# A change to a kernel

A Trainium2 kernel in raw Bass. Each change is traced through the code before it is run; then its result is given, and at the end why.

## The inputs

From the reference program:

~~~python
kernel_name = 'mk_adaln_d2_jaxref_r8_f68f57'
~~~

The reference program's inputs, by name, type and shape:

~~~text
L0_attn_hidden_states: float32 [2, 1024, 128]
L0_attn_Wq: float32 [1024, 128]
L0_attn_Wk: float32 [256, 128]
L0_attn_Wv: float32 [256, 128]
L0_attn_Wo: float32 [128, 1024]
L0_ffn_gate_w: float32 [32, 128]
L0_ffn_w1: float32 [32, 128, 96]
L0_ffn_w3: float32 [32, 128, 96]
L0_ffn_w2: float32 [32, 96, 128]
L0_ffn_e_bias: float32 [32]
L0_c: float32 [2, 128]
L0_wmod: float32 [128, 768]
L1_attn_W_q: float32 [128, 128]
L1_attn_b_q: float32 [128]
L1_attn_W_k: float32 [128, 128]
L1_attn_b_k: float32 [128]
L1_attn_W_v: float32 [128, 128]
L1_attn_b_v: float32 [128]
L1_attn_W_o: float32 [128, 128]
L1_attn_b_o: float32 [128]
L1_ffn_ln1_w: float32 [128]
L1_ffn_ln2_w: float32 [128]
L1_ffn_Wq: float32 [128, 128]
L1_ffn_bq: float32 [128]
L1_ffn_Wk: float32 [128, 32]
L1_ffn_bk: float32 [32]
L1_ffn_Wv: float32 [128, 32]
L1_ffn_bv: float32 [32]
L1_ffn_qn_w: float32 [8]
L1_ffn_kn_w: float32 [8]
L1_ffn_Wg: float32 [8, 8]
L1_ffn_bg: float32 [8]
L1_ffn_Wo: float32 [128, 128]
L1_ffn_bo: float32 [128]
L1_ffn_Wr: float32 [128, 8]
L1_ffn_br: float32 [8]
L1_ffn_W1: float32 [8, 128, 512]
L1_ffn_b1: float32 [8, 512]
L1_ffn_W2: float32 [8, 256, 128]
L1_ffn_b2: float32 [8, 128]
L1_c: float32 [2, 128]
L1_wmod: float32 [128, 768]
~~~

## The kernel

This version passes the check below. Parts that the changes do not touch are left out, as marked.

~~~python
from contextlib import ExitStack
import numpy as np
import concourse.bass as bass
from concourse import mybir
F32 = mybir.dt.float32
F32R = mybir.dt.float32r
BF16 = mybir.dt.bfloat16
U32 = mybir.dt.uint32
ALU = mybir.AluOpType
ACT = mybir.ActivationFunctionType
AX = mybir.AxisListType.X
P = 128
B, S, D = 2, 1024, 128
T = B * S
NT = T // P
NC = T // 512
TPB = S // P
CPB = S // 512
NH, NKV = 16, 4
REP = NH // NKV
MASKED = -1e30
LN_EPS, RMS_EPS = 1e-5, 1e-6
class Core:
    pass
def column(ap, n, inner):
    return ap.unsqueeze(2).broadcast_to((P, n, inner))
# ... lines 27 to 29 left out
        for ch in range(qt // 4 + 1):
# ... lines 31 to 35 left out
def stage_load(nc, k, a):
    with ExitStack() as c:
        sem = lambda n: c.enter_context(nc.semaphore(n))
        sb = lambda n, s, d=F32: c.enter_context(nc.sbuf_tensor(n, s, d))
        loaded, silu_done, mod_done, chain, masks_ready = (sem("ld_loaded"), sem("ld_silu"), sem("ld_mod"),
# ... lines 41 to 59 left out
        with nc.Block() as block:
            @block.sync
            def _(sp):
                for dst, src in first:
                    sp.dma_start(dst, src).then_inc(loaded, 16)
                for dst, src in later:
                    sp.dma_start(dst, src).then_inc(k.params_ld, 16)
                k.n_params = len(later)
            @block.scalar
            def _(act):
                act.wait_ge(loaded, 16 * len(first))
                nc.scalar.activation(sig[:, :, :], cT[:, :, :], ACT.Sigmoid).then_inc(silu_done, 1)
            @block.tensor
            def _(pe):
                pe.wait_ge(chain, 2)
                for layer in range(2):
                    for j in range(6):
                        last = nc.tensor.matmul(k.bank(layer)[:, 2 * j:2 * j + 2], wmod[:, layer, j * D:(j + 1) * D],
                                                cT[:, layer, :], start=True, stop=True)
                last.then_inc(mod_done, 1)
            @block.vector
            def _(dve):
                n = [0]
                def link(ins):
                    n[0] += 1
                    ins.then_inc(chain, 1)
                    dve.wait_ge(chain, n[0])
# ... lines 87 to 106 left out
def stage_norm(nc, k, name, src, dst, centred, eps, scale, shift, weight_tiles=None):
    HT = NT // B
    with ExitStack() as c:
        chain = c.enter_context(nc.semaphore(name + "chain"))
# ... lines 111 to 127 left out
        with nc.Block() as block:
            @block.vector
            def _(dve):
                n = [0]
                def link(ins):
                    n[0] += 1
                    ins.then_inc(chain, 1)
                    dve.wait_ge(chain, n[0])
# ... lines 136 to 141 left out
                for b, t in enumerate(halves):
                    dve.wait_ge(sq_ready, B * r + b + 1)
# ... lines 144 to 146 left out
                for b, t in enumerate(halves):
                    dve.wait_ge(std_ready, B * r + b + 1)
                    link(nc.vector.reciprocal(st[:, 3, t], st[:, 2, t]))
                    nc.vector.tensor_tensor(xc[:, t, :], base[:, t, :], column(st[:, 3, t], HT, D),
                                            ALU.mult).then_inc(xn_ready, 1)
                dve.wait_ge(turned, NC * r + 3)
# ... lines 153 to 163 left out
            def _(act):
                for b, t in enumerate(halves):
                    if centred:
                        act.wait_ge(xc_ready, B * c0 + b + 1)
                    nc.scalar.activation(sq[:, t, :], base[:, t, :], ACT.Square).then_inc(sq_ready, 1)
                for b, t in enumerate(halves):
                    act.wait_ge(var_ready, B * r + b + 1)
                    nc.scalar.activation(st[:, 2, t], st[:, 1, t], ACT.Sqrt).then_inc(std_ready, 1)
                for ch in on_act:
                    b = ch // CPB
                    act.wait_ge(turned, NC * r + ch + 1)
                    if shift is None:
                        ins = nc.scalar.activation(out(ch), k.bank(ch), ACT.Identity, scale=scale(b))
                    else:
                        ins = nc.scalar.activation(out(ch), k.bank(ch), ACT.Identity, bias=shift(b), scale=scale(b))
                    ins.then_inc(out_act, 1)
            @block.tensor
            def _(pe):
                for t in range(NT):
                    if t % HT == 0:
                        pe.wait_ge(xn_ready, B * r + t // HT + 1)
                    ins = nc.tensor.transpose(k.bank(t // 4)[:, (t % 4) * P:(t % 4 + 1) * P], xc[:, t, :], k.ident[:, :])
                    if t % 4 == 3:
                        ins.then_inc(turned, 1)
                if weight_tiles:
                    w, width, store = weight_tiles
                    for t in range(NT):
                        if t % 4 == 0:
                            pe.wait_ge(*scaled(t // 4))
                        if t >= 4:
                            pe.wait_ge(v_stored, tiles_before + t - 3)
                        nc.tensor.matmul(k.bank(4 + t % 4)[:, 0:width], dst[:, t * P:(t + 1) * P], w,
                                         start=True, stop=True).then_inc(v_done, 1)
def stage_turn(nc, k, name, src, dst, add, pre=None):
    with ExitStack() as c:
        sem = lambda n: c.enter_context(nc.semaphore(name + n))
# ... lines 200 to 202 left out
        with nc.Block() as block:
            @block.vector
            def _(dve):
                for ch in range(NC):
                    if pre:
                        pre(dve, ch).then_inc(ready, 1)
                for ch in range(NC):
                    dve.wait_ge(turned, NC * r + ch + 1)
                    o = dst[:, 4 * ch:4 * ch + 4, :]
                    i = k.bank(ch).rearrange("p (t d) -> p t d", t=4)
                    if add:
                        nc.vector.tensor_tensor(o, i, o, ALU.add)
                    else:
                        nc.vector.tensor_copy(o, i)
            @block.tensor
            def _(pe):
                for t in range(NT):
                    if pre and t % 4 == 0:
                        pe.wait_ge(ready, t // 4 + 1)
                    ins = nc.tensor.transpose(k.bank(t // 4)[:, (t % 4) * P:(t % 4 + 1) * P],
                                              src[:, t * P:(t + 1) * P], k.ident[:, :])
                    if t % 4 == 3:
                        ins.then_inc(turned, 1)
def stage_attention64(nc, k, name, hT, wqk, wo, y):
    G = NKV * B
    hd = 64
    scale = float(hd) ** -0.5
    NPROJ = CPB * (1 + REP // 2)
    NMAX = len(max_jobs())
# ... lines 232 to 256 left out
    with ExitStack() as c:
        sem = lambda n: c.enter_context(nc.semaphore(name + n))
# ... lines 259 to 265 left out
        wo_ld, sum_ld, rec_done, rec_st, rec_ld = (sem(n) for n in (
# ... lines 267 to 284 left out
        block = c.enter_context(nc.Block())
        @block.tensor
        def _(pe):
            def fill(kind, i, n, par, group, half):
# ... lines 289 to 312 left out
                else:
                    pe.wait_ge(m_ready, group + 1)
                    nc.tensor.transpose(bank[0:16, 0:P], k.mmax[:, 16 * i:16 * i + 16],
                                        k.ident[:, :]).then_inc(w_full, 1)
# ... lines 317 to 325 left out
            def scores(g, par, half, slot):
                h, kt = divmod(slot, TPB)
# ... lines 328 to 344 left out
            def values(g, par, slot):
                h, kt = divmod(slot, TPB)
# ... lines 347 to 379 left out
        def _(dve):
            def consume(kind, i, n, par, group):
                bank = W(i_of(n))
                n = total(n)
                if kind == "proj":
                    dve.wait_ge(q_hi, NPROJ * group + i + 1)
                    u, ch = divmod(i, CPB)
                    cols = slice(ch * 512, (ch + 1) * 512)
# ... lines 388 to 395 left out
                elif kind == "max":
                    dve.wait_ge(w_full, n + 1)
                    qt, ch, h0, n_h = MAX[i]
                    out = k.mraw[:, ch, :].rearrange("p (h t) -> p h t", t=TPB)[:, h0:h0 + n_h, qt]
# ... lines 400 to 402 left out
                else:
                    dve.wait_ge(w_full, n + 1)
                    ins = nc.vector.tensor_scalar(k.mT[0:16, i, :], bank[0:16, 0:P], -1.0, None, ALU.mult)
                ins.then_inc(w_free, 1)
                if kind == "max" and i == NMAX - 1:
# ... lines 408 to 410 left out
            def take_fin(i, n, b):
                dve.wait_ge(w_full, total(n) + 1)
                yc = y[:, b * S + i * 512:b * S + (i + 1) * 512]
                nc.vector.tensor_tensor(yc, W(i_of(n)), yc, ALU.add).then_inc(w_free, 1)
            def copy_out(g, h, ch):
                dve.wait_ge(pt_free, TPB * (REP * g + h) + 4 * (ch + 1) + PTR)
                dve.wait_ge(on_done, REP * g + h + 1)
                cols = slice(ch * 512, (ch + 1) * 512)
                nc.vector.tensor_copy(k.oU[0:65, h, cols], O[0:65, cols]).then_inc(oU_full, 1)
            def recips(g):
                dve.wait_ge(sum_ld, 16 * g)
                nc.vector.reciprocal(k.rs[:, :], k.sm[:, :]).then_inc(rec_done, 1)
            def normalise(g, h):
# ... lines 424 to 426 left out
                nc.vector.tensor_tensor(o, k.oU[0:hd, h, :], k.rB[0:hd, h * S:(h + 1) * S], ALU.mult)\
                    .then_inc(on_done, 1)
            def step(g, par, half, half1, prep, fin_):
                jobs = plan(prep, fin_)
                for slot in range(NSLOT):
                    if fin_ and slot == 0:
                        recips(g)
                    if fin_ and slot % TPB == NORM_SLOT:
                        normalise(g, slot // TPB)
# ... lines 436 to 440 left out
                    if slot % TPB >= TPB - CPB:
                        copy_out(g, slot // TPB, slot % TPB - (TPB - CPB))
# ... lines 443 to 458 left out
        def _(act):
            def round_high(i, n, par, group):
# ... lines 461 to 464 left out
                cols = slice(ch * 512, (ch + 1) * 512)
                if u == 0:
                    ins = nc.scalar.copy(k.kH[par][:, cols], W(i_of(n)))
                else:
                    for i in range(2):
                        ins = nc.scalar.copy(k.qA[par][0:hd, 2 * (u - 1) + i, cols], W(i_of(n))[i * hd:(i + 1) * hd, :])
                ins.then_inc(q_hi, 1)
            def step(g, par, half, half1, prep, fin_):
                jobs = plan(prep, fin_)
                for slot in range(NSLOT):
                    kt = slot % TPB
                    act.wait_ge(s_full, NSLOT * g + slot + 1)
                    act.wait_ge(pt_free, NSLOT * g + slot + 1)
                    nc.scalar.activation(k.PT[:, slot % PTR, kt * P:S], score_banks(slot)[:, kt * P:S], ACT.Exp,
                                         scale=scale).then_inc(p_full, 1)
                    for kind, i, n in jobs[slot]:
                        if kind == "proj":
# ... lines 482 to 484 left out
            for kind, i, n in sum(plan(True, False), []):
                if kind == "proj":
# ... lines 487 to 489 left out
        def _(pool):
            def prep_v(group, par, kv):
# ... lines 492 to 494 left out
                nc.gpsimd.tensor_copy(k.Vg[par][:, :, 0:hd], k.V[:, par * TPB:(par + 1) * TPB,
# ... lines 496 to 504 left out
            def spread(g):
                pool.wait_ge(rec_done, g)
# ... lines 507 to 546 left out
                sp.wait_ge(w_free, base(g) + LAST_FIN + 3)
                load_wo(half - 1 if par == 1 else half)
            load(0, 0, 0)
            rows(0, NPREP - 1)
            load(1, 1, 0)
            load_wo(0)
            rows(1, base(0) + NPREP - 1)
            with sp.Fori(0, (G - 2) // 2) as j:
                step(2 * j + 1, 1, j + 1)
                step(2 * j + 2, 0, j + 1)
            sp.wait_ge(w_free, base(G - 1) + NFIN - 1 + 3)
            load_wo(NKV - 1)
def i_of(n):
    return n[1]
def total(n):
    return n[0] + n[1]
def stage_attention8(nc, k, name, q_dram, k_dram, o_dram, oT):
    G = NKV * B
    hd = D // NH
    scale = float(hd) ** -0.5
    ROWS = 4 * hd
    CT = P // REP
    NMAX = len(max_jobs())
    NPREP = NMAX + 2
    NSLOT = REP * TPB
    PTR = 2 * REP
    MAX = max_jobs()
    RECIP_SLOT, NORM_SLOT, COPY_SLOT = 4, 14, 22
# ... lines 575 to 581 stand in the diff
        return NPREP * g + NPREP
    with ExitStack() as c:
        sem = lambda n: c.enter_context(nc.semaphore(name + n))
        w_full, w_free = sem("w_full"), sem("w_free")
        s_full, p_full = sem("s_full"), sem("p_full")
        pt_free = sem("pt_free")
        oU_full = sem("oU_full")
        chunk0 = sem("chunk0")
        v_done, m_ready = sem("v_done"), sem("m_ready")
        m_row = [sem("m_row0"), sem("m_row1")]
        in_ld = [sem("in_ld0"), sem("in_ld1")]
        sum_ld, rec_done, rec_st, rec_ld = (sem(n) for n in ("sum_ld", "rec_done", "rec_st", "rec_ld"))
        on_done, o_st = sem("on_done"), sem("o_st")
        passed = sem("passed")
        m_set = sem("m_set")
        oT_ld = sem("oT_ld")
        cleared = sem("cleared")
        rec_dram = nc.dram_tensor(name + "rec_dram", (REP, S), F32, kind="Internal").ap()
        IN_LD = 16 * 6
        O = k.ps[:, 6 * 512:8 * 512]
        def W(n):
            return k.bank(n % 2)
        def score_banks(slot):
            first = 2 + 2 * (slot % 2)
            return k.ps[:, first * 512:(first + 2) * 512]
        def steps(eng, step):
            step(0, 0, 0, first=True)
            with eng.Fori(0, (G - 2) // 2) as j:
# ... lines 610 to 612 left out
        def groups_read(g):
            return TPB * (g - 1) + 2
        block = c.enter_context(nc.Block())
        @block.tensor
        def _(pe):
            def fill(kind, i, n, first, par, group, half):
# ... lines 619 to 634 left out
                else:
                    pe.wait_ge(m_ready, group + 1)
                    nc.tensor.transpose(bank[0:16, 0:P], k.mmax[:, 16 * i:16 * i + 16],
                                        k.ident[:, :]).then_inc(w_full, 1)
# ... lines 639 to 668 left out
            def idle(g):
                pe.wait_ge(w_free, base(g) + 1)
                nc.tensor.matmul(W(0), k.ident[:, :], k.x[:, 0:4, :], start=True, stop=True)
            def step(g, par, half1, first=False, last=False):
                half = half1 - par if not first else 0
                for slot in range(NSLOT):
# ... lines 675 to 677 left out
                    jobs = [] if last else JOBS[slot]
# ... lines 679 to 690 left out
                values(g, par, TPB - 1, 1)
            for kind, i, n in sum(JOBS, []):
# ... lines 693 to 699 left out
        def _(dve):
            def consume(kind, i, n, first):
                bank = W(n)
                dve.wait_ge(w_full, first + n + 1)
                if kind == "max":
                    qt, ch, h0, n_h = MAX[i]
                    out = k.mraw[:, ch, :].rearrange("p (h t) -> p h t", t=TPB)[:, h0:h0 + n_h, qt]
# ... lines 707 to 709 left out
                else:
                    ins = nc.vector.tensor_scalar(k.mT[0:16, i, :], bank[0:16, 0:P], -1.0, None, ALU.mult)
                ins.then_inc(w_free, 1)
                if kind == "max" and i == NMAX - 1:
# ... lines 714 to 716 left out
            def copy_out(g, ch):
                if ch == 0:
                    dve.wait_ge(chunk0, g + 1)
                else:
                    dve.wait_ge(pt_free, TPB * g + TPB + 2)
                dve.wait_ge(on_done, g + 1)
                cols = slice(ch * 512, (ch + 1) * 512)
                nc.vector.tensor_copy(k.oU8[:, cols], O[:, cols]).then_inc(oU_full, 1)
            def recips(g):
                dve.wait_ge(sum_ld, 16 * REP * g)
                nc.vector.reciprocal(k.rs[:, :], k.sm[:, :]).then_inc(rec_done, 1)
            def normalise(g):
                dve.wait_ge(rec_ld, 16 * REP * g)
                dve.wait_ge(o_st, 16 * REP * g)
                nc.vector.tensor_tensor(k.oN8[:, :], k.oU8[:, :], k.rB[:, 0:S], ALU.mult).then_inc(on_done, 1)
            def step(g, par, half1, first=False, last=False):
                for slot in range(NSLOT):
# ... lines 734 to 739 left out
                    if not last:
                        for kind, i, n in JOBS[slot]:
# ... lines 742 to 748 left out
            for kind, i, n in sum(JOBS, []):
# ... lines 750 to 754 left out
        def _(act):
            def step(g, par, half1, first=False, last=False):
                for slot in range(NSLOT):
                    kt, h = divmod(slot, REP)
                    act.wait_ge(s_full, NSLOT * g + slot + 1)
                    if h == 0:
                        act.wait_ge(pt_free, TPB * g + kt + 1)
                    nc.scalar.activation(k.PT8[:, slot % PTR, kt * P:S], score_banks(slot)[:, kt * P:S], ACT.Exp,
                                         scale=scale).then_inc(p_full, 1)
            act.sem_inc(p_full, 2)
            act.sem_inc(pt_free, 2)
            steps(act, step)
        @block.gpsimd
        def _(pool):
            def prep_v(group, par, kv):
                if not (isinstance(group, int) and group == 0):
                    pool.wait_ge(pt_free, groups_read(group))
                pool.sem_inc(passed, 1)
                nc.gpsimd.tensor_copy(k.Vg[par][:, :, 0:hd], k.V[:, par * TPB:(par + 1) * TPB,
                                                                bass.ds(kv * hd, hd)]).then_inc(v_done, 1)
            nc.gpsimd.memset(k.qA[1][:, :, :].bitcast(F32), 0.0).then_inc(cleared, 1)
            for p in range(2):
                nc.gpsimd.memset(k.Vg[p][:, :, hd:hd + 1], 1.0)
                nc.gpsimd.memset(k.Vg[p][:, :, hd + 1:CT], 0.0)
            prep_v(0, 0, 0)
            prep_v(1, 1, 0)
            with pool.Fori(0, (G - 2) // 2) as j:
                prep_v(2 * j + 2, 0, j + 1)
                prep_v(2 * j + 3, 1, j + 1)
        @block.sync
        def _(sp):
# ... lines 786 to 812 left out
            def spread(g):
                sp.wait_ge(rec_done, g)
# ... lines 815 to 846 left out
            sp.wait_ge(oT_ld, 16 * B)
def stage_combine(nc, k, name, E, logits, comb_dram, gated, e_bias):
    with ExitStack() as c:
        sem = lambda n: c.enter_context(nc.semaphore(name + n))
        sb = lambda n, s, d=F32: c.enter_context(nc.sbuf_tensor(name + n, s, d))
        chain, scored, weights, turned, copied, stored = (
            sem(n) for n in ("chain", "scored", "weights", "turned", "copied", "stored"))
# ... lines 854 to 861 left out
        with nc.Block() as block:
            if gated:
                @block.scalar
                def _(act):
                    nc.scalar.activation(score[:, :, :], logits[:, :, :], ACT.Sigmoid).then_inc(scored, 1)
            @block.vector
            def _(dve):
                n = [0]
                def link(ins):
                    n[0] += 1
                    ins.then_inc(chain, 1)
                    dve.wait_ge(chain, n[0])
                ranked = logits
                if gated:
                    dve.wait_ge(scored, 1)
                    bias = e_bias.unsqueeze(1).broadcast_to((P, NT, E))
                    link(nc.vector.tensor_tensor(logits[:, :, :], score[:, :, :], bias, ALU.add))
# ... lines 879 to 886 left out
                for r in range(K):
# ... lines 888 to 890 left out
                    if r:
                        link(nc.vector.tensor_tensor(comb[:, :, :], comb[:, :, :], pick[:, :, :], ALU.add))
                if gated:
                    link(nc.vector.tensor_tensor(comb[:, :, :], comb[:, :, :], score[:, :, :], ALU.mult))
                    link(nc.vector.tensor_reduce(tot[:, 0, :], comb[:, :, :], AX, ALU.add))
                    link(nc.vector.reciprocal(tot[:, 1, :], tot[:, 0, :]))
                    link(nc.vector.tensor_tensor(comb[:, :, :], comb[:, :, :], column(tot[:, 1, :], NT, E), ALU.mult))
                nc.vector.tensor_copy(pick[:, 0, :], comb[:, 0, :]).then_inc(weights, 1)
                for ch in range(NC):
# ... lines 900 to 902 left out
            def _(pe):
                pe.wait_ge(weights, 1)
                for t in range(NT):
                    ins = nc.tensor.transpose(k.bank(t // 4)[0:E, (t % 4) * P:(t % 4 + 1) * P], comb[:, t, :],
                                              k.ident[:, :])
                    if t % 4 == 3:
                        ins.then_inc(turned, 1)
            @block.sync
            def _(sp):
                sp.wait_ge(copied, NC)
                sp.dma_start(comb_dram, k.cT[0:E, :]).then_inc(stored, 16)
                sp.wait_ge(stored, 16)
def stage_experts(nc, k, name, E, M, MT, hT, wa, wb, wd, bias, comb_dram, b2, finish):
    with ExitStack() as c:
        sem = lambda n: c.enter_context(nc.semaphore(name + n))
# ... lines 918 to 927 left out
        seeded, y_full, chain = sem("seeded"), sem("y_full"), sem("chain")
# ... lines 929 to 931 left out
        JOBS = NC * MT
# ... lines 933 to 954 left out
        with nc.Block() as block:
            @block.sync
            def _(sp):
                def one(x, e):
                    return x[bass.ds(e, 1)].rearrange("o p n -> (o p) n")
                def load_up(e, par):
                    sp.dma_start(wUp[:, par, 0:MT * M], one(wa, e)).then_inc(ld_up[par], 16)
                    sp.dma_start(wUp[:, par, MT * M:UP], one(wb, e)).then_inc(ld_up[par], 16)
                def load_down(e, par):
                    sp.dma_start(wD[0:M, par, :], one(wd, e)).then_inc(ld_dn[par], 16)
                def load(e, par):
                    sp.dma_start(k.cb[0:M, par, :], comb_dram[bass.ds(e, 1), :].broadcast_to((M, T)))\
                        .then_inc(ld[par], 16)
                    if bias is not None:
                        sp.dma_start(bi[:, par, :], one(bias, e)).then_inc(ld[par], 16)
                for e in range(2):
                    load_up(e, e)
                    load_down(e, e)
                load(0, 0)
                load(1, 1)
                with sp.Fori(1, E // 2) as j:
                    for par in range(2):
                        sp.wait_ge(w_low, 2 * (2 * j + par - 1))
                        load_up(2 * j + par, par)
                        load_down(2 * j + par, par)
                        sp.wait_ge(a_free, JOBS * (2 * j + par - 1) + 2)
                        load(2 * j + par, par)
            @block.tensor
            def _(pe):
                def up(e, par, i):
# ... lines 985 to 987 left out
                    pe.wait_ge(up_free, JOBS * e + i + 1)
                    cols = slice(ch * 512, (ch + 1) * 512)
# ... lines 990 to 995 left out
                def down(e, par, i):
# ... lines 997 to 999 left out
                    pe.wait_ge(a_full, JOBS * e + i + 1)
# ... lines 1001 to 1007 left out
                for ch in range(NC):
                    nc.tensor.matmul(acc(ch), seed_w, (k.cT[0:rows, ch * 512:(ch + 1) * 512]),
                                     start=True, stop=False, skip_group_check=True)
                pe.wait_ge(h_low, NC)
                up(0, 0, 0)
                up(0, 0, 1)
                def expert(e, par, half, first=False, last=False):
                    for i in range(JOBS):
                        if i + 2 < JOBS:
                            up(e, par, i + 2)
                        elif not last:
                            up(e + 1, 1 - par, i + 2 - JOBS)
                        if i:
                            down(e, par, i - 1)
                        elif not first:
                            down(e - 1, 1 - par, JOBS - 1)
                pairs(pe, expert)
                down(E - 1, 1, JOBS - 1)
                nc.tensor.matmul(acc(NC - 1), k.zero[:, :], k.cT[0:1, (NC - 1) * 512:NC * 512], start=False, stop=True,
                                 skip_group_check=True).then_inc(y_full, 1)
            @block.scalar
            def _(act):
                def split(e, par, half):
                    act.wait_ge(ld_up[par], 32 * (half + 1))
                    nc.scalar.copy(wH[par], wUp[:, par, :]).then_inc(w_high, 1)
                def split_down(e, par, half):
                    act.wait_ge(ld_dn[par], 16 * (half + 1))
                    nc.scalar.copy(dH[par], wD[0:M, par, :]).then_inc(w_high, 1)
                def high(n, i):
                    act.wait_ge(f_full, n + 1)
                    act.wait_ge(a_free, n + 1)
                    nc.scalar.copy(fH[0:M, i % 2, :], k.hid[0:M, i % 2, :]).then_inc(f_high, 1)
                split(0, 0, 0)
                split_down(0, 0, 0)
                for ch in range(NC):
                    cols = slice(ch * 512, (ch + 1) * 512)
                    nc.scalar.copy(hH[:, cols], hT[:, cols]).then_inc(h_high, 1)
                def expert(e, par, half, first=False, last=False):
                    if bias is not None:
                        act.wait_ge(ld[par], NLD * (half + 1))
                    for i in range(JOBS):
                        m = i % MT
                        act.wait_ge(up_full, JOBS * e + i + 1)
# ... lines 1051 to 1061 left out
                        if i or not first:
                            high(JOBS * e + i - 1, i + 1)
                pairs(act, expert)
                high(JOBS * E - 1, 1)
            @block.gpsimd
            def _(pool):
                def low(n, out, whole, high):
                    pool.wait_ge(w_high, n + 1)
                    pool.sem_inc(passed, 1)
                    nc.gpsimd.tensor_tensor(out, whole, high.bitcast(F32), ALU.subtract).then_inc(w_low, 1)
                with pool.Fori(0, E // 2) as j:
                    for par in range(2):
                        low(4 * j + 2 * par, wL[par], wUp[:, par, :], wH[par])
                        low(4 * j + 2 * par + 1, dL[par], wD[0:M, par, :], dH[par])
            @block.vector
            def _(dve):
# ... lines 1078 to 1084 left out
                for ch in range(NC):
                    cols = slice(ch * 512, (ch + 1) * 512)
                    dve.wait_ge(h_high, ch + 1)
                    nc.vector.tensor_tensor(hL[:, cols], hT[:, cols], hH[:, cols].bitcast(F32), ALU.subtract)\
                        .then_inc(h_low, 1)
                def expert(e, par, half, first=False, last=False):
                    dve.wait_ge(ld[par], NLD * (half + 1))
                    for i in range(JOBS):
                        ch, m = divmod(i, MT)
                        n = JOBS * e + i
                        dve.wait_ge(s_full, n + 1)
                        ga, gb = up_banks(i)
                        gate = k.gate[0:M, i % 2, :]
                        mul = k.gmul[0:M, i % 2, :]
                        if bias is None:
                            nc.vector.tensor_tensor(mul, gb[0:M, :], gate, ALU.mult).then_inc(up_free, 1)
                        else:
                            nc.vector.scalar_tensor_tensor(out=mul, in0=ga[0:M, :], scalar=bi[0:M, par, m:m + 1],
                                                           in1=gate, op0=ALU.add, op1=ALU.mult).then_inc(up_free, 1)
                        if i or not first:
                            low(n - 1, i + 1)
                        dve.wait_ge(up_free, n + 3)
                        nc.vector.tensor_tensor(k.hid[0:M, i % 2, :], mul, k.cb[0:M, par, ch * 512:(ch + 1) * 512],
                                                ALU.mult).then_inc(f_full, 1)
                pairs(dve, expert)
                low(JOBS * E - 1, 1)
                dve.wait_ge(y_full, 1)
                finish(dve, acc, chain)
def stage_linear(nc, k, hT, y):
# ... lines 1114 to 1122 stand in the diff
        oT = k.rB_flat
        den = sb("den", [P, NT, NH])
        rden = sb("rden", [P, NT, NH])
        o = k.tmp0
# ... lines 1127 to 1158 stand in the diff
                        ins.then_inc(o_turned, 1)
                for ch in range(NC):
# ... lines 1161 to 1206 stand in the diff
                                            k.mod_col(1, 2, ch // CPB), ALU.add, ALU.mult)
def stage_rope(nc, k, qkv, q_dram, k_dram):
    HQK = NH + NKV
    hd = D // NH
    with ExitStack() as c:
        sem = lambda n: c.enter_context(nc.semaphore("rope" + n))
        sb = lambda n, s, d=F32: c.enter_context(nc.sbuf_tensor("rope" + n, s, d))
        chain, var_ready, std_ready, ready, turned, high, low, stored, cleared = (
            sem(n) for n in ("chain", "var", "std", "ready", "turned", "high", "low", "stored", "cleared"))
        r = k.rope_out
        sq = k.rope_sq
        ms = sb("ms", [P, 3, NT * HQK])
        qh = k.qA[1][:, :, :].rearrange("p h q -> p (h q)")
        kh = k.qB[0][0:32, :, :].rearrange("p h q -> p (h q)")
        with nc.Block() as block:
            @block.vector
            def _(dve):
                n = [0]
                def link(ins):
                    n[0] += 1
                    ins.then_inc(chain, 1)
                    dve.wait_ge(chain, n[0])
                for b in range(B):
                    tiles = slice(b * TPB, (b + 1) * TPB)
                    x = qkv[:, tiles, 0:HQK * hd].rearrange("p t (h e) -> p t h e", h=HQK)
                    o = r[:, tiles, :].rearrange("p t (h e) -> p t h e", h=HQK)
                    s = sq[:, tiles, :].rearrange("p t (h e) -> p t h e", h=HQK)
                    cos, sin = (k.rope[:, i, :, :].unsqueeze(2).broadcast_to((P, TPB, HQK, hd // 2)) for i in range(2))
                    lo, hi = slice(0, hd // 2), slice(hd // 2, hd)
                    link(nc.vector.tensor_tensor(o[:, :, :, lo], x[:, :, :, lo], cos, ALU.mult))
                    link(nc.vector.tensor_tensor(o[:, :, :, hi], x[:, :, :, lo], sin, ALU.mult))
                    link(nc.vector.tensor_tensor(s[:, :, :, lo], x[:, :, :, hi], sin, ALU.mult))
                    link(nc.vector.tensor_tensor(s[:, :, :, hi], x[:, :, :, hi], cos, ALU.mult))
                    link(nc.vector.tensor_tensor(o[:, :, :, lo], o[:, :, :, lo], s[:, :, :, lo], ALU.subtract))
                    link(nc.vector.tensor_tensor(o[:, :, :, hi], o[:, :, :, hi], s[:, :, :, hi], ALU.add))
                link(nc.vector.tensor_copy(k.V[:, :, 0:NKV * hd], qkv[:, :, HQK * hd:]))
                link(nc.vector.tensor_tensor(sq[:, :, :], r[:, :, :], r[:, :, :], ALU.mult))
                rv = r[:, :, :].rearrange("p t (h e) -> p (t h) e", h=HQK)
                link(nc.vector.tensor_reduce(ms[:, 0, :], sq[:, :, :].rearrange("p t (h e) -> p (t h) e", h=HQK), AX,
                                             ALU.add))
                nc.vector.tensor_scalar(ms[:, 0, :], ms[:, 0, :], 1.0 / hd, RMS_EPS, ALU.mult, ALU.add)\
                    .then_inc(var_ready, 1)
                dve.wait_ge(std_ready, 1)
                link(nc.vector.reciprocal(ms[:, 2, :], ms[:, 1, :]))
                link(nc.vector.tensor_tensor(rv, rv, column(ms[:, 2, :], NT * HQK, hd), ALU.mult))
                w = k.row("qk_w").unsqueeze(1).broadcast_to((P, NT, HQK * hd))
                nc.vector.tensor_tensor(r[:, :, :], r[:, :, :], w, ALU.mult).then_inc(ready, 1)
                for ch in range(NC):
                    cols = slice(ch * 512, (ch + 1) * 512)
                    lows = slice(T + ch * 512, T + (ch + 1) * 512)
# ... lines 1257 to 1262 left out
            def _(act):
                act.wait_ge(var_ready, 1)
                nc.scalar.activation(ms[:, 1, :], ms[:, 0, :], ACT.Sqrt).then_inc(std_ready, 1)
                for ch in range(NC):
                    cols = slice(ch * 512, (ch + 1) * 512)
                    act.wait_ge(turned, ch + 1)
                    nc.scalar.copy(qh[:, cols], k.bank(ch)).then_inc(high, 1)
                    nc.scalar.copy(kh[:, cols], k.bank(4 + ch)[0:32, :]).then_inc(high, 1)
            @block.tensor
            def _(pe):
                pe.wait_ge(ready, 1)
                for t in range(NT):
                    cols = slice((t % 4) * P, (t % 4 + 1) * P)
                    nc.tensor.transpose(k.bank(t // 4)[:, cols], r[:, t, 0:D], k.ident[:, :])
                    ins = nc.tensor.transpose(k.bank(4 + t // 4)[0:32, cols], r[:, t, D:D + 32], k.ident[:, :])
                    if t % 4 == 3:
                        ins.then_inc(turned, 1)
            @block.gpsimd
            def _(pool):
                nc.gpsimd.memset(k.qA[0][:, :, :].bitcast(F32), 0.0)
                for stack in (k.kL[0], k.kL[1], k.kH[0], k.kH[1]):
                    ins = nc.gpsimd.memset(stack[:, :].bitcast(F32), 0.0)
                ins.then_inc(cleared, 1)
                pool.wait_ge(cleared, 1)
                for p in range(2):
                    nc.gpsimd.memset(k.kH[p][4 * hd:4 * hd + 1, :].bitcast(F32), 1.0)
            @block.sync
            def _(sp):
                sp.wait_ge(low, 2 * NC)
                for part in range(2):
                    cols = slice(part * T, (part + 1) * T)
                    sp.dma_start(q_dram[part].rearrange("h d q -> (h d) q"), qh[:, cols].bitcast(F32)).then_inc(stored, 16)
                    for copy in range(2):
                        at = (2 * part + copy) * hd
                        sp.dma_start(k_dram[:, at:at + hd, :].rearrange("h d q -> h d q"),
                                     kh[:, cols].bitcast(F32)).then_inc(stored, 16)
                sp.wait_ge(stored, 96)
def stage_gate(nc, k, hT, oT):
    g = k.tmp1_flat
    with ExitStack() as c:
        sem = lambda n: c.enter_context(nc.semaphore("gate" + n))
        gate_full, gated, prod, out_full = (sem(n) for n in ("full", "gated", "prod", "out"))
        with nc.Block() as block:
            @block.tensor
            def _(pe):
                for ch in range(NC):
                    nc.tensor.matmul(k.bank(ch), k.wg[:, :], oT[:, ch * 512:(ch + 1) * 512], start=True,
                                     stop=True).then_inc(gate_full, 1)
                for ch in range(NC):
                    pe.wait_ge(prod, ch + 1)
                    nc.tensor.matmul(k.bank(4 + ch), k.wo1[:, :], oT[:, ch * 512:(ch + 1) * 512], start=True,
                                     stop=True).then_inc(out_full, 1)
            @block.scalar
            def _(act):
                for ch in range(NC):
                    act.wait_ge(gate_full, ch + 1)
                    nc.scalar.activation(g[:, ch * 512:(ch + 1) * 512], k.bank(ch), ACT.Sigmoid,
                                         bias=k.col("bg")).then_inc(gated, 1)
            @block.vector
            def _(dve):
                for ch in range(NC):
                    cols = slice(ch * 512, (ch + 1) * 512)
                    dve.wait_ge(gated, ch + 1)
                    nc.vector.tensor_tensor(oT[:, cols], oT[:, cols], g[:, cols], ALU.mult).then_inc(prod, 1)
                for ch in range(NC):
                    cols = slice(ch * 512, (ch + 1) * 512)
                    dve.wait_ge(out_full, ch + 1)
                    nc.vector.scalar_tensor_tensor(out=hT[:, cols], in0=k.bank(4 + ch), scalar=k.col("ffn_bo"),
                                                   in1=hT[:, cols], op0=ALU.add, op1=ALU.add)
def stage_store(nc, k, out):
    with ExitStack() as c:
        stored = c.enter_context(nc.semaphore("out_stored"))
        with nc.Block() as block:
            @block.sync
            def _(sp):
                sp.dma_start(out.rearrange("b (t p) d -> p (b t) d", p=P), k.x[:, :, :]).then_inc(stored, 16)
                sp.wait_ge(stored, 16)
COLS = ["lin_bo", "bg", "ffn_bo", "ln1", "ln2"]
ROWS = [("e_bias", 32), ("lin_b", 3 * D), ("ffn_b", 192), ("qk_w", 160), ("br", 8)]
def program(nc, a, out):
    k = Core()
    with ExitStack() as c:
        sb = lambda n, s, d=F32: c.enter_context(nc.sbuf_tensor(n, s, d))
        k.ps = c.enter_context(nc.psum_tensor("ps", [P, 8 * 512], F32))
        k.bank = lambda i: k.ps[:, i * 512:(i + 1) * 512]
        k.x = sb("x_res", [P, NT, D])
        k.hT = sb("hT", [P, T])
# ... lines 1350 to 1355 left out
        k.Vg = [sb(f"Vg{p}", [P, TPB, 65]) for p in range(2)]
# ... lines 1357 to 1383 left out
        k.mraw = sb("mraw", [P, 2, REP * TPB])
        k.mmax = sb("mmax", [P, REP * TPB])
# ... lines 1386 to 1388 left out
        k.ident = sb("ident", [P, P])
        k.ident_bf = sb("ident_bf", [P, P], BF16)
        k.masks = sb("masks", [P, 2, P], BF16)
        k.mod = sb("mod", [P, 2, 6, B])
        k.dec = sb("dec", [P, TPB])
        k.rope = sb("rope", [P, 2, TPB, 4])
        k.iota = sb("iota", [P, 32])
        k.headmask = sb("headmask", [P, D])
        k.headsel = sb("headsel", [P, NH])
# ... lines 1398 to 1403 left out
        k.lin_w = sb("lin_w", [P, 3 * D])
# ... lines 1405 to 1421 left out
        q_dram, k_dram = dram("q_split", (2, NH, 8, T)), dram("k_split", (NKV, 32, T))
        o_dram = dram("o_heads", (NH, 8, T))
# ... lines 1424 to 1433 left out
        stage_norm(nc, k, "n0", k.x, k.hT, True, LN_EPS, m0(1), m0(0), (k.wv0[:, :], 256, store_v))
        with nc.Block() as block:
            @block.gpsimd
            def _(pool):
                nc.gpsimd.memset(k.y[:, :], 0.0)
            @block.sync
            def _(sp):
                sp.wait_ge(k.params_ld, 16 * k.n_params)
        stage_attention64(nc, k, "a0", k.hT, a["wqk0"], a["wo0"], k.y)
        def scale_y(layer, j):
            def pre(dve, ch):
                yc = k.y[:, ch * 512:(ch + 1) * 512]
                return nc.vector.tensor_scalar(yc, yc, k.mod_col(layer, j, ch // CPB), None, ALU.mult)
# ... lines 1447 to 1483 left out
        def finish1(dve, acc, chain):
            for ch in range(NC):
                yc = k.y[:, ch * 512:(ch + 1) * 512]
                nc.vector.tensor_tensor(yc, acc(ch), k.hT[:, ch * 512:(ch + 1) * 512], ALU.add).then_inc(chain, 1)
                dve.wait_ge(chain, ch + 1)
# ... lines 1489 to 1492 left out
def constants():
# ... lines 1494 to 1500 left out
    dec = np.exp(-pos / f(S)).astype(f).reshape(TPB, P).T
# ... lines 1502 to 1557 left out
~~~

## The check

Each version is built for the chip and then run in the instruction-level simulator with its race detector on. The run must end, and the outputs must be finite and agree with the reference within bounds. A version can fail by a data race, a semaphore race, a deadlock, NaN or inf, wrong values, a read of memory that it has not written, or a refusal by the build. The simulator fills memory that was never written with NaN and refuses most reads of bytes that still belong to an earlier tile.

## Change 1, to the kernel above

~~~diff
--- before.py
+++ after.py
@@ -575,7 +575,7 @@
     WARM = 4
     JOBS = [[] for _ in range(NSLOT)]
     for i in range(NMAX):
-        JOBS[4 + i * 21 // NMAX].append(("max", i, i))
+        JOBS[3 + i * 22 // NMAX].append(("max", i, i))
     for i in range(2):
         JOBS[25].append(("turn", i, NMAX + i))
     def base(g):
@@ -1114,9 +1114,11 @@
     with ExitStack() as c:
         sem = lambda n: c.enter_context(nc.semaphore("lin" + n))
         sb = lambda n, s, d=F32: c.enter_context(nc.sbuf_tensor("lin" + n, s, d))
-        proj, taken, chain, kv_full, kv_ready, q_turned, qT_ready, out_full, out_ready, o_turned, oT_ready, y_full = (
-            sem(n) for n in ("proj", "taken", "chain", "kv_full", "kv_ready", "q_turned", "qT_ready", "out_full",
-                             "out_ready", "o_turned", "oT_ready", "y_full"))
+        ones, proj, taken, decayed, kv_full, kv_ready, q_turned, qT_ready = (
+            sem(n) for n in ("ones", "proj", "taken", "decayed", "kv_full", "kv_ready", "q_turned", "qT_ready"))
+        out_full, den_done, o_copied, rec_done, o_ready, o_turned, oT_ready, y_full = (
+            sem(n) for n in ("out_full", "den_done", "o_copied", "rec_done", "o_ready", "o_turned", "oT_ready",
+                             "y_full"))
         qkv = k.V2
         KV = sb("KV", [P, B, D + NH])
         qT = k.oU_flat
@@ -1127,32 +1129,37 @@
         with nc.Block() as block:
             @block.tensor
             def _(pe):
+                pe.wait_ge(ones, 1)
+                for t in range(NT + 2):
+                    if t < NT:
+                        if t >= 2:
+                            pe.wait_ge(taken, t - 1)
+                        nc.tensor.matmul(k.bank(t % 2)[:, 0:3 * D], hT[:, t * P:(t + 1) * P], k.lin_w[:, :],
+                                         start=True, stop=True).then_inc(proj, 1)
+                    if t >= 2:
+                        u = t - 2
+                        pe.wait_ge(decayed, u + 1)
+                        ins = nc.tensor.matmul(k.bank(2 + u // TPB)[:, 0:D + 1], qkv[:, u, D:2 * D],
+                                               qkv[:, u, 2 * D:3 * D + 1], start=(u % TPB == 0),
+                                               stop=(u % TPB == TPB - 1))
+                        if u % TPB == TPB - 1:
+                            ins.then_inc(kv_full, 1)
+                        ins = nc.tensor.transpose(k.bank(4 + u // 4)[:, (u % 4) * P:(u % 4 + 1) * P], qkv[:, u, 0:D],
+                                                  k.ident[:, :])
+                        if u % 4 == 3:
+                            ins.then_inc(q_turned, 1)
+                pe.wait_ge(kv_ready, B)
                 for t in range(NT):
-                    if t >= 2:
-                        pe.wait_ge(taken, t - 1)
-                    nc.tensor.matmul(k.bank(t % 2)[:, 0:3 * D], hT[:, t * P:(t + 1) * P], k.lin_w[:, :],
-                                     start=True, stop=True).then_inc(proj, 1)
-                pe.wait_ge(taken, NT + 1)
-                for b in range(B):
-                    for t in range(TPB):
-                        tt = b * TPB + t
-                        ins = nc.tensor.matmul(k.bank(2 + b)[:, 0:D + 1], qkv[:, tt, D:2 * D], qkv[:, tt, 2 * D:3 * D + 1],
-                                               start=(t == 0), stop=(t == TPB - 1))
-                    ins.then_inc(kv_full, 1)
+                    if t % 4 == 0:
+                        pe.wait_ge(qT_ready, t // 4 + 1)
+                    if t >= 4:
+                        pe.wait_ge(den_done, t - 3)
+                        pe.wait_ge(o_copied, t - 3)
+                    nc.tensor.matmul(k.bank(t % 4)[:, 0:D + NH], qT[:, t * P:(t + 1) * P], KV[:, t // TPB, :],
+                                     start=True, stop=True).then_inc(out_full, 1)
                 for t in range(NT):
-                    ins = nc.tensor.transpose(k.bank(4 + t // 4)[:, (t % 4) * P:(t % 4 + 1) * P], qkv[:, t, 0:D],
-                                              k.ident[:, :])
-                    if t % 4 == 3:
-                        ins.then_inc(q_turned, 1)
-                pe.wait_ge(kv_ready, 1)
-                pe.wait_ge(qT_ready, NC)
-                for t in range(NT):
-                    if t >= 2:
-                        pe.wait_ge(out_ready, t - 1)
-                    nc.tensor.matmul(k.bank(t % 2)[:, 0:D + NH], qT[:, t * P:(t + 1) * P], KV[:, t // TPB, :],
-                                     start=True, stop=True).then_inc(out_full, 1)
-                pe.wait_ge(out_ready, NT + 1)
-                for t in range(NT):
+                    if t % TPB == 0:
+                        pe.wait_ge(o_ready, t // TPB + 1)
                     ins = nc.tensor.transpose(k.bank(4 + t // 4)[:, (t % 4) * P:(t % 4 + 1) * P], o[:, t, :],
                                               k.ident[:, :])
                     if t % 4 == 3:
@@ -1161,46 +1168,46 @@
                     pe.wait_ge(oT_ready, ch + 1)
                     nc.tensor.matmul(k.bank(ch), k.lin_wo[:, :], oT[:, ch * 512:(ch + 1) * 512],
                                      start=True, stop=True).then_inc(y_full, 1)
+            @block.scalar
+            def _(act):
+                for t in range(NT):
+                    act.wait_ge(taken, t + 1)
+                    nc.scalar.activation(qkv[:, t, 0:2 * D], qkv[:, t, 0:2 * D], ACT.Relu,
+                                         scale=k.dec[:, t % TPB:t % TPB + 1]).then_inc(decayed, 1)
+                for ch in range(NC):
+                    act.wait_ge(q_turned, ch + 1)
+                    nc.scalar.copy(qT[:, ch * 512:(ch + 1) * 512], k.bank(4 + ch)).then_inc(qT_ready, 1)
+                for t in range(NT):
+                    act.wait_ge(out_full, t + 1)
+                    nc.scalar.copy(o[:, t, :], k.bank(t % 4)[:, 0:D]).then_inc(o_copied, 1)
+                for ch in range(NC):
+                    act.wait_ge(o_turned, ch + 1)
+                    nc.scalar.copy(oT[:, ch * 512:(ch + 1) * 512], k.bank(4 + ch)).then_inc(oT_ready, 1)
             @block.vector
             def _(dve):
-                n = [0]
-                def link(ins):
-                    n[0] += 1
-                    ins.then_inc(chain, 1)
-                    dve.wait_ge(chain, n[0])
-                link(nc.vector.memset(qkv[:, :, 3 * D:3 * D + 1], 1.0))
+                nc.vector.memset(qkv[:, :, 3 * D:3 * D + 1], 1.0).then_inc(ones, 1)
                 for t in range(NT):
                     dve.wait_ge(proj, t + 1)
                     nc.vector.tensor_tensor(qkv[:, t, 0:3 * D], k.bank(t % 2)[:, 0:3 * D], k.row("lin_b"),
                                             ALU.add).then_inc(taken, 1)
-                dve.wait_ge(taken, NT)
-                for b in range(B):
-                    v = qkv[:, b * TPB:(b + 1) * TPB, 0:2 * D]
-                    ins = nc.vector.scalar_tensor_tensor(out=v, in0=v, scalar=0.0, in1=column(k.dec[:, :], TPB, 2 * D),
-                                                         op0=ALU.max, op1=ALU.mult)
-                ins.then_inc(taken, 1)
                 for b in range(B):
                     dve.wait_ge(kv_full, b + 1)
                     nc.vector.tensor_tensor(KV[:, b, 0:D], k.bank(2 + b)[:, 0:D], k.headmask[:, :], ALU.mult)
-                    ins = nc.vector.tensor_scalar(KV[:, b, D:D + NH], k.headsel[:, :], k.bank(2 + b)[:, D:D + 1], None,
-                                                  ALU.mult)
-                ins.then_inc(kv_ready, 1)
-                for ch in range(NC):
-                    dve.wait_ge(q_turned, ch + 1)
-                    nc.vector.tensor_copy(qT[:, ch * 512:(ch + 1) * 512], k.bank(4 + ch)).then_inc(qT_ready, 1)
-                for t in range(NT):
-                    dve.wait_ge(out_full, t + 1)
-                    bank = k.bank(t % 2)
-                    nc.vector.tensor_scalar(den[:, t, :], bank[:, D:D + NH], RMS_EPS, None, ALU.add)
-                    nc.vector.tensor_copy(o[:, t, :], bank[:, 0:D]).then_inc(out_ready, 1)
-                dve.wait_ge(out_ready, NT)
-                link(nc.vector.reciprocal(rden[:, :, :], den[:, :, :]))
-                ov = o[:, :, :].rearrange("p t (h e) -> p (t h) e", h=NH)
-                nc.vector.tensor_tensor(ov, ov, column(rden[:, :, :].rearrange("p t h -> p (t h)"), NT * NH, D // NH),
-                                        ALU.mult).then_inc(out_ready, 1)
-                for ch in range(NC):
-                    dve.wait_ge(o_turned, ch + 1)
-                    nc.vector.tensor_copy(oT[:, ch * 512:(ch + 1) * 512], k.bank(4 + ch)).then_inc(oT_ready, 1)
+                    nc.vector.tensor_scalar(KV[:, b, D:D + NH], k.headsel[:, :], k.bank(2 + b)[:, D:D + 1], None,
+                                            ALU.mult).then_inc(kv_ready, 1)
+                for b in range(B):
+                    for t in range(b * TPB, (b + 1) * TPB):
+                        dve.wait_ge(out_full, t + 1)
+                        nc.vector.tensor_scalar(den[:, t, :], k.bank(t % 4)[:, D:D + NH], RMS_EPS, None, ALU.add)\
+                            .then_inc(den_done, 1)
+                    tiles = slice(b * TPB, (b + 1) * TPB)
+                    dve.wait_ge(den_done, (b + 1) * TPB)
+                    nc.vector.reciprocal(rden[:, tiles, :], den[:, tiles, :]).then_inc(rec_done, 1)
+                    dve.wait_ge(rec_done, b + 1)
+                    dve.wait_ge(o_copied, (b + 1) * TPB)
+                    ov = o[:, tiles, :].rearrange("p t (h e) -> p (t h) e", h=NH)
+                    r = rden[:, tiles, :].rearrange("p t h -> p (t h)")
+                    nc.vector.tensor_tensor(ov, ov, column(r, TPB * NH, D // NH), ALU.mult).then_inc(o_ready, 1)
                 for ch in range(NC):
                     dve.wait_ge(y_full, ch + 1)
                     nc.vector.tensor_scalar(y[:, ch * 512:(ch + 1) * 512], k.bank(ch), k.col("lin_bo"),
~~~

### Trace

1. The hunks, in the diff's order.
 - `JOBS` in `stage_attention8`: the first "max" slot moves from 4 to 3 and the spread from 21 to 22 slots. Indices i and order are unchanged. It touches `w_full`, `w_free` and the W banks 0 and 1.
 - Semaphores of `stage_linear`: `chain` and `out_ready` go. `ones`, `decayed`, `den_done`, `o_copied`, `rec_done` and `o_ready` come.
 - PE: projection (banks 0, 1), KV accumulation (banks 2, 3) and q transposes (banks 4 to 7) become one loop with a lag of two tiles. The output matmuls rotate over banks 0 to 3. The o transposes wait per batch.
 - ACT: a new block with Relu and decay in place, copies to `qT`, copies to `o`, and copies to `oT`.
 - DVE: bias add, KV masking, `den`, then reciprocal and multiply per batch. The copies leave it.

2. Slots of the first hunk. The last max job is i = NMAX-1, at 3 + 22(NMAX-1)//NMAX, which is at most 24. The turns stay in slot 25, so order still holds and NSLOT = 32 is not exceeded. The counts `base(g) = NPREP * g + NPREP` are independent of slots.

3. Does a job in slot 3 meet `RECIP_SLOT = 4`? DVE may now wait on `w_full` for a slot-3 job before it reaches `recips(g)`. If SP loaded group g+1 only after `sp.wait_ge(rec_done, g)`, a cycle would form: PE on `in_ld`, DVE on `w_full`, SP on `rec_done`. The SP order of load and spread is in lines 786 to 846, left out. Nothing printed shows the cycle, so this remains an open risk and not a finding.

4. PE first loop. At t=0 and t=1 PE waits `ones` 1 and writes banks 0 and 1. At t=2 it waits `taken` 1, which DVE gives after reading bank 0, and rewrites bank 0. Then u=0 waits `decayed` 1. ACT gives that after `taken` 1. At t=9, `taken` 8 frees bank 1 and u=7 closes bank 2 with `kv_full` 1. At t=17 there is no projection; u=15 waits `decayed` 16 and gives `kv_full` 2 and `q_turned` 4. DVE needs only `proj` and ACT only `taken` here, so no circular wait exists.

5. KV operands. k comes from `qkv[:, u, D:2D]`, written by DVE and then by ACT. v comes from columns 2D to 3D, written by DVE before `taken` u+1, which ACT waited before `decayed` u+1. Column 3D comes from the memset behind `ones`. All three precede the matmul. Memset and bias add touch disjoint columns, so dropping the `chain` wait exposes nothing.

6. Do interleaved writes break the accumulation in bank 2? Its start is at u=0 and its stop at u=7. The Trainium skill's PSUM page says a starting matmul clears bits of its own 2 KiB bank only. The projections use banks 0 and 1, the transposes 4 and 5. The second batch uses bank 3. The sum survives.

7. Arithmetic of ACT. The old form was max(x, 0) times dec, for q and k. The new form is Relu(dec·x) with `scale=k.dec[:, t % TPB:t % TPB + 1]`. `dec = np.exp(-pos / f(S))` is positive, so both agree. For t=8 the column is 0, as the old per-batch slice gave. Scale as a [P,1] operand is legal on ScalarE. The in-place range 0:2D is not written again by DVE.

8. `qT` copies. ACT reads bank 4+ch after `q_turned` ch+1. PE later rewrites banks 4 to 7 with o transposes. Before those it passed the wait at t=12 for `qT_ready` 4, so the old contents are consumed.

9. KV readiness. DVE writes `KV[:, b, 0:D]` and then the head columns with `kv_ready`. VectorE is strict FIFO by the skill, and the increment rides on the later write. The total is 2 = B, matching the PE wait. Those same waits release banks 2 and 3 before the output matmuls at t=2 and t=3. Banks 0 and 1 were released by `taken` 16 through `decayed` 16.

10. Output loop. t=0 to 3 write banks 0 to 3 once `qT_ready` 1 holds. At t=4 PE waits `den_done` 1 and `o_copied` 1 before rewriting bank 0. At t=12 it waits 9 of each, needing tile 8. At t=15 it waits 12 of each, tile 11, which is bank 3. Both readers of the right tile are covered.

11. Can batch 0's finish block PE for ever? DVE does den 0 to 7, waits `den_done` 8 (its own), gives the reciprocal, waits `rec_done` 1 and `o_copied` 8. ACT reaches 8 on `out_full` 8, and PE at t=7 needs only counts of 4. DVE then resumes at tile 8. No cycle.

12. Are the two readers ordered with each other? ACT reads `k.bank(t % 4)[:, 0:D]` and DVE reads `k.bank(t % 4)[:, D:D + NH]`, both behind `out_full` t+1 and nothing else. For t=4, PE signals once and both may start together on bank 0. The columns are disjoint and both only read, so no bytes race. The skill's PSUM page nevertheless says that two engines on one bank and quadrant at once raise a collision on the chip, reads against reads included. This is a real fault on hardware. Whether the check's detector counts a read beside a read is not shown by any printed line.

13. `den` and `rden`. The reciprocal of tiles 0 to 7 waits `den_done` 8 and the multiply waits `rec_done` 1, so the same-engine read-after-write hazard on VectorE is fenced. For batch 1 the counts are 16, 2 and `o_copied` 16. The multiply rewrites `o[:, tiles, :]` after ACT wrote them. ACT's later tiles are disjoint from batch 0's. Each row of r has 8·16 values spread over D//NH = 8, matching `ov`.

14. The tail. At t=0 PE waits `o_ready` 1 and at t=8 `o_ready` 2. Transposes read `o`, ACT copies after `o_turned`, and the final matmuls wait `oT_ready` ch+1. Banks 0 to 3 are then free, since `o_ready` 2 follows all den reads and all o copies. DVE reads bank ch after `y_full` ch+1, and ACT no longer touches those banks.

15. Semaphores. Each of `taken`, `decayed`, `den_done`, `o_copied`, `rec_done` and `o_ready` has one incrementing engine, and increments follow that engine's order. No removed name is waited on in the printed new lines: `chain` and `out_ready` vanish with all their uses. The last lines of the stage use only `y_full`.

16. Weighing. All byte hazards, bank reuses and counts close. Two risks remain: the simultaneous ACT and DVE reads of one bank in step 12, which would be met as B if the detector applies the chip's rule to two reads, and the hidden SP order in step 3, which would be D. The riskiest new access is the output matmul's rewrite of bank t % 4, closed by `pe.wait_ge(o_copied, t - 3)` together with the `den_done` wait. The forecast leans to a pass, with B as the main alternative.

Verdict before the run: it passes the check (chance of passing: 64 in 100).

### Result

The version failed with a data race.

~~~text
PsumBankConflict: PSUM bank conflict (core 0): Activation READ(ps) and the earlier DVE READ(ps) both use PSUM bank 0, partitions 0-31, and nothing orders them: the earlier instruction is DVE instruction #1097 and engine Activation is only synchronized with DVE instructions through #1096.
Prior Instruction I-5581 : DVE TensorScalarPtr wait:S[linout_full]>=1 out=[dt.float32@linden_set:[[256, 128], [1, 16]]] in=[dt.float32@ps_set+128:[[4096, 128], [1, 16]], 0.000001] op0=AluOpType.add reverse0=False op1=AluOpType.bypass reverse1=False apply_transpose=False is_tensor_scalar_addr=False is_scalar_tensor_tensor=False is_tensor_tensor_scan=False negate_second_output=False  update:S[linden_done]++1
Current Instruction I-5500 : ACT TensorCopy wait:S[linout_full]>=1 out=[dt.float32@oU_set+2048:[[4096, 128], [1, 128]]] in=[dt.float32@ps_set:[[4096, 128], [1, 128]]]  update:S[lino_copied]++1
~~~

## Trying a fix

Step 12 found this fault: Activation's copy for `lino_copied` and DVE instruction #1097, the add for `linden_done`, both read bank 0, and both wait only for `linout_full` >= 1. A repair must order ACT behind DVE; the waits in `stage_linear` for `o_copied` forbid the opposite order nowhere.

~~~diff
--- before.py
+++ after.py
@@ -1180,4 +1180,5 @@
                 for t in range(NT):
                     act.wait_ge(out_full, t + 1)
+                    act.wait_ge(den_done, t + 1)
                     nc.scalar.copy(o[:, t, :], k.bank(t % 4)[:, 0:D]).then_inc(o_copied, 1)
                 for ch in range(NC):
~~~

Each ACT copy of tile t now follows DVE's read of the same bank, and PE already waits for both before rewriting it. No cycle arises: DVE waits for `o_copied` 8 only after giving `den_done` 8, and 16 after 16. The remaining risk is the slot-3 job of `stage_attention8`, which may meet the left-out load order or the `WARM` matmuls on `W(0)`. A pass is favoured. Chance of passing: 77 in 100.

The patched version passed the check.

The run confirms that `act.wait_ge(den_done, t + 1)` cures the conflict; the patched version was not run on a chip. The overlap of the two reads of one tile is given up, and so is that of ACT's copies of tiles 8 to 11 with batch 0's reciprocal and multiply, because those two stand before the `den` add of tile 8 in DVE's queue. "A repair must order ACT behind DVE" is too strong: `den` could wait for `o_copied` instead, since ACT's copy needs only `out_full`. The forecast's `WARM` and load-order risks were guesses at left-out lines.

## Why change 1 failed

The deciding rule is in the Trainium skill's PSUM page: two engines may not access one bank × quadrant at once, reads against reads included, whatever the columns. Before the change DVE made both reads, so the pair was not one of two engines. A chip can be harmed too, where the two reads overlap in time: that page measured ScalarE-read with VectorE-read raising `PSUM_COLLISION` (status 1004), colliding readers mostly getting wrong data. This kernel on a chip: not run.

The trace in hindsight. Step 12 found the exact pair and called it "a real fault on hardware". It then held that "Whether the check's detector counts a read beside a read is not shown by any printed line", and step 16 turned that doubt into a pass. Nothing supported the hope that the check is laxer than the chip's rule, so the bank conflict should have ranked first.

Step 16 named the output matmul's rewrite of bank `t % 4` the riskiest new access. Step 10's waits close that one: they cover both readers against PE's rewrite, but order neither reader against the other.

The risk left open in step 3, a cycle through the slot-3 job, lies in code that the patched version keeps, and its run met no deadlock. The recounts in steps 2, 4, 10, 11 and 13 hold.

To carry over. When a change brings a second engine to a PSUM bank, as by splitting a tile's evacuation between ACT and DVE, check that something orders the two engines' accesses in each bank × quadrant they share, even where both only read and their columns are disjoint. A shared wait on the matmul's semaphore does not order two readers.
